# A change to a kernel

A Trainium2 kernel in Tile. Each change is traced through the code before it is run; then its result is given, and at the end why.

## The inputs

From the reference program:

~~~python
kernel_name = 'mk_decoder_postln_d1_seqx_r4_746a5a'
~~~

The reference program's inputs, by name, type and shape:

~~~text
x: float32 [16, 512, 256]
ctx_1024: float32 [16, 64, 256]
mask_BxS2_bf1: bool [16, 64]
L0_attn_Wq: float32 [256, 256]
L0_attn_bq: float32 [256]
L0_attn_Wk: float32 [2, 256, 256]
L0_attn_bk: float32 [2, 256]
L0_attn_Wv: float32 [2, 256, 256]
L0_attn_bv: float32 [2, 256]
L0_attn_Wo: float32 [256, 256]
L0_attn_bo: float32 [256]
L0_attn_ln_g: float32 [256]
L0_attn_ln_b: float32 [256]
L0_xattn_Wq: float32 [1024, 256]
L0_xattn_Wkv: float32 [2048, 256]
L0_xattn_Wout: float32 [256, 1024]
L0_xattn_b_out: float32 [256]
L0_ffn_router_w: float32 [8, 256]
L0_ffn_router_b: float32 [8]
L0_ffn_experts_inter: float32 [8, 256, 1024]
L0_ffn_experts_out: float32 [8, 1024, 256]
~~~

## The kernel

This version passes the check below. Parts that the changes do not touch are left out, as marked.

~~~python
from contextlib import ExitStack
import concourse.bass as bass
import concourse.tile as tile
from concourse import mybir
from concourse.bass import ds
from concourse.masks import make_identity
from concourse._compat import with_exitstack
FP = mybir.dt.float32
I32 = mybir.dt.int32
U8 = mybir.dt.uint8
AF = mybir.ActivationFunctionType
ALU = mybir.AluOpType
AX = mybir.AxisListType
PSUM = bass.MemoryType.PSUM
DRAM = bass.MemoryType.DRAM
P = 128
EPS = 1e-5
MASKED = -1e30
FLT_MIN = 2.0 ** -126
WAIT = "wait"
class Model:
    WIDE = {"PE": 0.25, "DVE": 0.15, "Activation": 0.15, "Pool": 0.15}
    def __init__(self, nc):
        self.nc, self.free, self.dma, self.took, self.end = nc, {}, 0.0, 0.0, 0.0
        self.made, self.used, self.slots, self.rows, self.seen = {}, {}, {}, P, 0
    def tile(self, name, key, bufs):
        q = self.slots.setdefault(key, [])
        at = 0.0
        if len(q) >= bufs:
            old = min(q, key=lambda n: self.used.get(n, (0.0, None))[0])
            q.remove(old)
            at = self.used.get(old, (0.0, None))[0]
        q.append(name)
        self.made[name] = self.used[name] = (at, None)
# ... lines 35 to 96 left out
class Pool:
    def __init__(self, model, pool, bufs):
        self.model, self.pool, self.bufs = model, pool, bufs
    def tile(self, shape, dtype, tag, name, **kw):
        t = self.pool.tile(shape, dtype, tag=tag, name=name, **kw)
        self.model.tile(t.name, (id(self.pool), tag), kw.get("bufs", self.bufs))
        return t
# ... lines 104 to 129 left out
):
    nc = tc.nc
    B, S, C = x.shape
    J = context.shape[1]
    NT = S // P
    NC = C // P
    K = attn_wk.shape[0]
    INNER = x_wq.shape[0]
    NH = 16
    HD = C // NH
    NP = INNER // P
    SCALE = (INNER // NH) ** -0.5
    STATE_SCALE = (1.0 / 1024.0) ** K
    E, _, FF = w_inter.shape
    NF = FF // P
    CAP = -(-(B * S) // E)
    HEAD_B = CAP // S
    GB = 2
    FIRST = 4
    QB = 4
    CX = C + E
    TB = 256
    outf = out.rearrange("b s c -> (b s) c")
    model = Model(nc)
    def pool(stack, name, bufs, **kw):
        return Pool(model, stack.enter_context(tc.tile_pool(name=name, bufs=bufs, **kw)), bufs)
    const = pool(ctx, "const", 1)
    small = pool(ctx, "small", 4)
    psp = pool(ctx, "psp", 8, space=PSUM)
    dram = ctx.enter_context(tc.tile_pool(name="dram", bufs=1, space=DRAM))
    def bank(name):
        return psp.tile([P, 512], FP, tag="ps", name=name)
    def scalar_first():
        model.run()
        pe, dve, act = (model.free.get(e, 0.0) for e in ("PE", "DVE", "Activation"))
        return max(act, pe) <= max(dve, pe)
    def evac(dst, src):
        if scalar_first():
            nc.scalar.copy(dst, src)
        else:
            nc.vector.tensor_copy(dst, src)
    def row(name, src, n):
        t = const.tile([P, n], FP, tag=name, name=name)
        nc.sync.dma_start(out=t, in_=src.partition_broadcast(P))
        return t
    def col(name, src):
        t = const.tile([P, NC], FP, tag=name, name=name)
        with nc.allow_non_contiguous_dma(reason="a small vector"):
            nc.sync.dma_start(out=t, in_=src.rearrange("(k p) -> p k", p=P))
        return t
    nc.scalar.preload_act_table_set("natural_log_exp_and_others")
    ident = const.tile([P, P], FP, tag="ident", name="ident")
    make_identity(nc, ident)
    eps = const.tile([P, 1], FP, tag="eps", name="eps")
    nc.gpsimd.memset(eps, EPS)
    not_last = const.tile([P, 1], FP, tag="not_last", name="not_last")
    nc.vector.tensor_scalar(not_last, ident[:, P - 1:P], -1.0, 1.0, ALU.mult, ALU.add)
    x2_head = const.tile([P, HEAD_B, NT, CX], FP, tag="x2_head", name="x2_head")
    w_all = const.tile([P, B * NT, E], FP, tag="w_all", name="w_all")
    NTT = B * NT
    n_i = const.tile([P, 1], I32, tag="n_i", name="n_i")
    x2_rest = dram.tile([(B - HEAD_B) * S, C], FP, tag="x2_rest", name="x2_rest")
    k_dram = dram.tile([B // GB, P, NP, GB * J], FP, tag="k_dram", name="k_dram")
    vo_dram = dram.tile([B, J, NH, CX], FP, tag="vo_dram", name="vo_dram")
    def transposed(dst, src, view=lambda t: t, ones=False):
        for cc in range(NC):
            ps = bank("ps_t")
            for t in range(NT):
                nc.tensor.transpose(ps[:, t * P:(t + 1) * P], src[:, t, cc * P:(cc + 1) * P], ident)
            v = view(dst[:, cc, :])
            if len(v.shape) > 2:
                ps = ps.rearrange("p (q n) -> p q n", n=P) if len(v.shape) == 3 else ps.rearrange(
                    "p (q t i) -> p q t i", q=NT, t=NT
                )
            if ones and cc == NC - 1:
                nc.vector.tensor_scalar(v, ps, not_last, ident[:, P - 1:P], ALU.mult, ALU.add)
            elif ones:
                nc.scalar.copy(v, ps)
            else:
                evac(v, ps)
    def to_blocks(src):
        xb = wk1.tile([P, NT, NC, NT, 32], FP, tag="xb", name="xb")
        for q in range(NT):
            nc.vector.transpose(
                xb[:, :, :, q, :].rearrange("p k c j -> p c k j"),
                src[:, q, :C].rearrange("p (c k j) -> p c k j", c=NC, j=32),
            )
            if q < NT - 1:
                yield 1.3
        return xb
    def from_blocks(dst, there):
        for k in range(NT):
            nc.scalar.dma_start(
                out=dst[k * 32:(k + 1) * 32].rearrange("i t c n -> i t (c n)"),
                in_=there[:, :, k, :].rearrange("t i n -> i t n"),
            )
    def moments(NT=NT):
        st = small.tile([P, NT, nc.vector.BN_STATS_DIM], FP, tag="bn_st", name="bn_st")
        return st, small.tile([P, NT, nc.vector.BN_AGGR_DIM], FP, tag="bn_mv", name="bn_mv")
    def moment(mm, t, src):
        nc.vector.bn_stats(mm[0][:, t, :], src[:, :C])
        nc.vector.bn_aggr(mm[1][:, t, :], mm[0][:, t, :])
    def normalized(dst, src, NT=NT, mm=None):
        rstd = small.tile([P, NT], FP, tag="rstd", name="rstd")
        if mm is None:
            mm = moments(NT)
            for t in range(NT):
                moment(mm, t, src(t))
        mv = mm[1]
        yield WAIT
        nc.scalar.activation(rstd, mv[:, :, 1], AF.Ln, bias=eps)
        nc.scalar.activation(rstd, rstd, AF.Exp, scale=-0.5)
        yield WAIT
        off = small.tile([P, NT], FP, tag="off", name="off")
        nc.vector.scalar_tensor_tensor(off, mv[:, :, 0], -1.0, rstd, ALU.mult, ALU.mult)
        yield WAIT
        for t in range(NT):
            nc.scalar.activation(
                dst[:, t, :], src(t), AF.Identity, bias=off[:, t:t + 1], scale=rstd[:, t:t + 1]
            )
    with ExitStack() as att:
        wp = pool(att, "wp", 1)
        wqT = wp.tile([P, NC, C], FP, tag="wqT", name="wqT")
        bq_cols = wp.tile([P, NC, P], FP, tag="bq_cols", name="bq_cols")
        bq_state = wp.tile([P, CX], FP, tag="bq_state", name="bq_state")
        m = wp.tile([P, NC, CX], FP, tag="m", name="m")
        wk = wp.tile([P, NC, K, C], FP, tag="wk", name="wk")
        wv = wp.tile([P, NC, K, C], FP, tag="wv", name="wv")
        bk_row = wp.tile([P, K, C], FP, tag="bk_row", name="bk_row")
        bv_row = wp.tile([P, K, C], FP, tag="bv_row", name="bv_row")
        nbk = wp.tile([P, K, NC], FP, tag="nbk", name="nbk")
        wo = wp.tile([P, NC, CX], FP, tag="wo", name="wo")
        xwq = wp.tile([P, NP, C], FP, tag="xwq", name="xwq")
        headmask = wp.tile([P, NC, P], FP, tag="headmask", name="headmask")
        gp = pool(att, "gp", 2)
        wk1 = pool(att, "wk1", 1)
        wk2 = pool(att, "wk2", 2)
        def load_gram_x(b, eng=nc.sync):
            t = gp.tile([P, NT, C + 1], FP, tag="gx", name="gx")
            nc.gpsimd.memset(t[:, :, C:], 1.0)
            pieces = 1 if 0 < b < FIRST else NT
            n_ = NT // pieces
            for i in range(pieces):
                if b < FIRST:
                    eng.dma_start(
                        out=t[:, i * n_:(i + 1) * n_, :C],
                        in_=x[b, i * n_ * P:(i + 1) * n_ * P, :].rearrange("(t p) c -> p t c", p=P),
                    )
                else:
                    eng.dma_start(
                        out=t[i * 32:(i + 1) * 32, :, :C],
                        in_=x[b, i * P:(i + 1) * P, :].rearrange("(q j) c -> j q c", j=32),
                    )
            return t
        gram_x = {0: load_gram_x(0)}
        early = wk1.tile([P, NC * GB * NP * P], FP, tag="kq", name="early")
# ... lines 286 to 290 left out
        def plus_identity(w):
            for cc in range(NC):
                d = slice(cc * P, (cc + 1) * P)
                nc.vector.tensor_add(w[:, cc, d], w[:, cc, d], ident)
        def key_weights():
            for k in range(K):
                nc.sync.dma_start(out=wk[:, :, k, :], in_=attn_wk[k].rearrange("(c p) d -> p c d", p=P))
            nc.sync.dma_start(out=rw, in_=router_w)
            for k in range(K):
                with nc.allow_non_contiguous_dma(reason="a small vector"):
                    nc.sync.dma_start(out=nbk[:, k, :], in_=attn_bk[k].rearrange("(c p) -> p c", p=P))
            for k in range(K):
                nc.sync.dma_start(out=bk_row[:, k, :], in_=attn_bk[k].partition_broadcast(P))
        def finish_key_weights():
            for k in range(K):
                plus_identity(wk[:, :, k, :])
            nc.vector.tensor_scalar_mul(nbk, nbk, float(S))
# ... lines 308 to 317 left out
        def rest_of_weights(sp):
# ... lines 319 to 323 left out
            bout = const.tile([P, CX], FP, tag="bout", name="bout")
# ... lines 325 to 330 left out
        def finish_weights():
            for k in range(K):
                plus_identity(wv[:, :, k, :])
            plus_identity(wq)
            cs["ready"] = True
        def router_columns(rw):
            rs = small.tile([E, 1], FP, tag="rs", name="rs")
            nc.vector.tensor_reduce(rs, rw, AX.X, ALU.add)
            nc.vector.tensor_scalar(rs, rs, -1.0 / C, 1.0 / C, ALU.mult, ALU.add)
            nc.vector.tensor_scalar(rw, rw, rs[:, 0:1], None, ALU.add)
            yield WAIT
            ps = bank("ps_rw")
            for cc in range(NC):
                nc.tensor.transpose(ps[:, cc * E:(cc + 1) * E], rw[:, cc * P:(cc + 1) * P], ident[:E, :E])
            nc.vector.tensor_copy(m[:, :, C:], ps[:, :NC * E].rearrange("p (k e) -> p k e", e=E))
# ... lines 346 to 371 left out
        BJ = B * J
        def load_context(sp, q):
            t = wk2.tile([P, 4, C], FP, tag="vo", name="cn", bufs=6)
            nc.sync.dma_start(
                out=t,
                in_=context.rearrange("b j c -> (b j) c")[q * 512:(q + 1) * 512, :].rearrange(
                    "(i p) c -> p i c", p=P
                ),
            )
            return t
        def load_wkv(sp, r4):
            t = wk2.tile([P, 4, C], FP, tag="vo", name="nat", bufs=6)
            nc.sync.dma_start(out=t, in_=x_wkv[r4 * 512:(r4 + 1) * 512, :].rearrange("(r p) c -> p r c", p=P))
            return t
        NG = 512 // (GB * J)
        held = {}
        def context_rows(r, q):
# ... lines 389 to 395 left out
            if r % 3 and r < NP:
                st = sp.tile([P, 2, CX], FP, tag="vst", name="stk", bufs=4)
                st = st.rearrange("p a c -> p (a c)")[:, :512]
            else:
                st = sp.tile([P, 512], FP, tag="st", name="st")
            evac(st, ps)
            return st
        def context_keys():
            cT = held["cT"] = sp.tile([P, NC, BJ], FP, tag="cT", name="cT", bufs=1)
            held["wT"] = {}
            def contexts(q, nat):
                yield from until(lambda: made(nat))
                transposed(cT[:, :, q * 512:(q + 1) * 512], nat)
                yield WAIT
            yield from contexts(0, nats.pop(0))
            for r4 in range(2 * NP // 4):
                nat = nats.pop(0)
                yield from until(lambda: made(nat))
                wT = held["wT"][r4] = sp.tile([P, NC, 512], FP, tag="wT", name="wT")
# ... lines 415 to 431 left out
            last = small.tile([P, NP], FP, tag="last", name="last", bufs=1)
            nc.vector.tensor_copy(last, xwq[:, :, C - 1])
            nc.vector.tensor_sub(xwq, xwq, last.unsqueeze(2).to_broadcast([P, NP, C]))
        def context_values(q):
            def times_wout(r, st):
                for g in range(NG):
                    vst = sp.tile([P, 2, CX], FP, tag="vst", name="vst", bufs=4)
# ... lines 439 to 461 left out
        def output_weights():
            xwoutT = held["xwoutT"] = sp.tile([P, NP, CX], FP, tag="xwoutT", name="xwoutT", bufs=1)
            for hf in range(2):
                nato = wk2.tile([P, NC, INNER // 2], FP, tag="vo", name="nato", bufs=6)
# ... lines 466 to 480 left out
                for i in range(NP // 2):
                    for oc in range(NC):
# ... lines 483 to 485 left out
                        )
                r = hf * NP // 2
                nc.vector.tensor_copy(
                    xwoutT[:, r:r + NP // 2, C:], ps[:, :NP // 2 * E].rearrange("p (r e) -> p r e", e=E)
                )
                yield
        def gram(b, u4):
            gx = gram_x.pop(b)
            yield from until(lambda: made(gx))
            ps = bank("ps_g")
            for t in range(NT):
# ... lines 497 to 504 left out
            g = gp.tile([P, 4, P], FP, tag="g", name="g", bufs=5)
# ... lines 506 to 508 left out
            nc.vector.tensor_copy(u4[:, 1, b % QB:b % QB + 1], ps[:, C + P + 1:C + P + 2])
            yield WAIT
            ps = bank("ps_gt")
            nc.tensor.transpose(ps[:, :P], g[:, 1, :], ident)
            evac(g[:, 3, :], ps[:, :P])
            grams[b] = g
            if b >= FIRST:
                yield WAIT
                xb = yield from to_blocks(gx)
                yield WAIT
                x_blocks[b] = dram.tile([NT, 32, NT, NC * P], FP, tag=f"x_blocks{b}", name="x_blocks")
                nc.scalar.dma_start(
                    out=x_blocks[b].rearrange("t i k n -> (t i) (k n)"), in_=xb.rearrange("p k c q j -> p (k c q j)")
                )
            if b + 2 < B:
                gram_x[b + 2] = load_gram_x(b + 2)
            yield WAIT
        def key_sums(u4):
            ps = bank("ps_ks")
            for k in range(K):
                for dc in range(NC):
                    o = (k * NC + dc) * QB
                    for cc in range(NC):
# ... lines 532 to 535 left out
            ks4 = gp.tile([P, K * NC, QB], FP, tag="ks4", name="ks4")
# ... lines 537 to 539 left out
            )
            return ks4
        def grams_of(bs):
            for b in bs:
                if b % QB == 0:
                    sums["u4"] = gp.tile([P, NC, QB], FP, tag="u4", name="u4")
                    sums[b // QB] = sums["u4"], []
                yield from gram(b, sums["u4"])
                if b % QB == QB - 1:
                    sums[b // QB][1].append(key_sums(sums["u4"]))
                    yield WAIT
        grams, sums, x_blocks = {}, {}, {}
        def load_x(b):
            t = wk1.tile([P, NT, CX], FP, tag="xt", name="xt")
            nc.sync.dma_start(out=t[:, :, :C], in_=x[b].rearrange("(t p) c -> p t c", p=P))
            return t
        def self_attention(b, done):
            xt = load_x(b)
            g, (u4, ks4) = grams.pop(b), (sums[b // QB][0], sums[b // QB][1][0])
            sk = wk1.tile([P, K, NC, P], FP, tag="sk", name="sk")
            xT = wk1.tile([P, NT, NC, P], FP, tag="xT", name="xT")
            if b >= FIRST:
                from_blocks(xT, x_blocks.pop(b))
            def g_times_wk(k):
                gk = wk1.tile([P, NC, C], FP, tag="gk", name="gk", bufs=2)
                for cc in range(NC):
                    ps = bank("ps_gk")
                    for j in range(NC):
                        blk = g[:, (0, 3)[j] if cc == 0 else (1, 2)[j], :]
                        nc.tensor.matmul(ps[:, :C], blk, wk[:, j, k, :], start=(j == 0), stop=(j == NC - 1))
                    nc.vector.scalar_tensor_tensor(
                        gk[:, cc], bk_row[:, k], u4[:, cc, b % QB:b % QB + 1], ps[:, :C], ALU.mult, ALU.add
                    )
                return gk
            def states(k, gk):
                ps = bank("ps_s")
                for dc in range(NC):
# ... lines 577 to 581 left out
                for dc in range(NC):
                    d = slice(dc * P, (dc + 1) * P)
                    nc.vector.scalar_tensor_tensor(
                        sk[:, k, dc, :], bv_row[:, k, d], ks4[:, k * NC + dc, b % QB:b % QB + 1], ps[:, d],
                        ALU.mult, ALU.add,
                    )
            gk0 = g_times_wk(0)
            yield
            gk1 = g_times_wk(1)
            yield WAIT
            states(0, gk0)
            yield
            states(1, gk1)
            finished["states"] = b + 1
            yield
            state = wk1.tile([P, NC, P], FP, tag="state", name="state")
            nc.vector.tensor_mul(state, sk[:, 0], sk[:, 1])
            nc.vector.scalar_tensor_tensor(state, state, STATE_SCALE, headmask, ALU.mult, ALU.mult)
            if b < FIRST:
                yield from until(lambda: made(xt))
                transposed(xT.rearrange("p t c n -> p c t n"), xt, lambda t: t)
            yield WAIT
            ps = bank("ps_m")
            for cc in range(NC):
                for dc in range(NC):
                    nc.tensor.matmul(
                        ps[:, cc * C + dc * P:cc * C + (dc + 1) * P], wqT[:, dc, cc * P:(cc + 1) * P],
                        state[:, dc, :], start=True, stop=True,
                    )
            nc.scalar.copy(m[:, :, :C], ps.rearrange("p (k c) -> p k c", k=NC))
            ps = bank("ps_b")
            for dc in range(NC):
                nc.tensor.matmul(
                    ps[:, dc * P:(dc + 1) * P], bq_cols[:, dc, :], state[:, dc, :], start=True, stop=True
                )
            nc.scalar.copy(bq_state[:, :C], ps[:, :C])
            yield WAIT
            yield from until(lambda: made(xT))
            z = wk1.tile([P, NT, CX], FP, tag="z", name="z")
            mm = moments()
            for t in range(NT):
                ps = bank("ps_o")
# ... lines 624 to 627 left out
                nc.vector.tensor_add(z[:, t, :], ps[:, :CX], bq_state)
                moment(mm, t, z[:, t, :])
                yield
            yield from normalized(z[:, :, :C], lambda t: z[:, t, :C], mm=mm)
            yield WAIT
            zT = wk1.tile([P, NC, S], FP, tag="xT", name="zT")
            for cc in range(NC):
                ps = bank("ps_zt")
                for t in range(NT):
                    nc.tensor.transpose(ps[:, t * P:(t + 1) * P], z[:, t, cc * P:(cc + 1) * P], ident)
                nc.scalar.activation(
                    zT[:, cc, :], ps, AF.Identity, bias=cs["shift"][:, cc:cc + 1], scale=cs["gain"][:, cc:cc + 1]
                )
            nc.gpsimd.tensor_copy(xt[:, :, C:], z[:, :, C:])
            nc.gpsimd.tensor_add(xt[:, :, :C], xt[:, :, :C], cs["bo"].unsqueeze(1).to_broadcast([P, NT, C]))
            yield WAIT
            mm = moments()
            for t in range(NT):
                ps = bank("ps_p")
                for cc in range(NC):
                    nc.tensor.matmul(
                        ps[:, :CX], zT[:, cc, t * P:(t + 1) * P], wo[:, cc, :], start=(cc == 0), stop=(cc == NC - 1)
                    )
                nc.vector.tensor_add(xt[:, t, :], ps[:, :CX], xt[:, t, :])
                moment(mm, t, xt[:, t, :])
                yield
            yield from until(lambda: finished["routing"] >= b - 1)
            x1 = wk2.tile([P, NT, CX], FP, tag="x1", name="x1")
            yield from normalized(x1, lambda t: xt[:, t, :], mm=mm)
            yield WAIT
            x1T = wk2.tile([P, NC, S], FP, tag="x1T", name="x1T")
            transposed(x1T, x1, lambda t: t.rearrange("p (t q i) -> p q t i", q=NT, t=NT), ones=True)
            yield WAIT
            nc.gpsimd.tensor_add(x1, x1, cs["bout"].unsqueeze(1).to_broadcast([P, NT, CX]))
            done[b] = x1, x1T
        group = {}
        def context_group(g):
            kT = wk1.tile([P, NP, GB * J], FP, tag="kT", name="kT")
            nc.sync.dma_start(out=kT, in_=k_dram[g])
            m8 = wk1.tile([P, GB, J], U8, tag="m8", name="m8")
            nc.sync.dma_start(out=m8, in_=mask[g * GB:(g + 1) * GB].partition_broadcast(P))
            mrow = wk1.tile([P, GB, J], FP, tag="mrow", name="mrow")
            nc.vector.tensor_copy(mrow, m8)
            nc.vector.tensor_scalar(mrow, mrow, -1.0, -MASKED, ALU.add, ALU.mult)
            nc.vector.tensor_scalar(mrow, mrow, ident[:, P - 1:P], None, ALU.mult)
            mb = mrow.unsqueeze(2).to_broadcast([P, GB, 4, J])
            kq = wk1.tile([P, NC, GB, NP, 2, J], FP, tag="kq", name="kq")
            for cc in range(NC):
                for r4 in range(NP // 4):
                    ps = [bank("ps_kq0"), bank("ps_kq1")]
                    for i in range(4):
                        r = r4 * 4 + i
                        for h in range(2):
                            q = slice(h * J, (h + 1) * J)
                            nc.tensor.matmul(
                                ps[h][:, i * P:(i + 1) * P], xwq[q, r, cc * P:(cc + 1) * P], kT[q, r, :],
                                start=True, stop=True,
                            )
                    for h in range(2):
                        dst = kq[:, cc, :, r4 * 4:r4 * 4 + 4, h, :]
                        src = ps[h].rearrange("p (i b j) -> p b i j", i=4, b=GB)
                        if cc == NC - 1:
                            nc.vector.tensor_add(dst, src, mb)
                        else:
                            nc.scalar.copy(dst, src)
            yield WAIT
            group[g] = kq
        def cross_attention(b, x1, x1T):
            bl = b % GB
            if bl == 0:
                yield from context_group(b // GB)
            kq = group[b // GB][:, :, bl].rearrange("p c r h j -> p c (r h j)")
            vos = []
            def load_vo():
                c = len(vos)
                t = wk2.tile([P, NH // 4, CX], FP, tag="vo", name="vo", bufs=6)
                h0 = c % 4 * NH // 4
                for q in range(P // 32):
                    nc.sync.dma_start(
                        out=t[q * 32:(q + 1) * 32], in_=vo_dram[b, c // 4 * 32:(c // 4 + 1) * 32, h0:h0 + NH // 4, :]
                    )
                vos.append(t)
            def load_first():
                yield from until(lambda: ("values", b // (B // 2)) in held)
                for _ in range(6):
                    load_vo()
            beside(cross_st, load_first())
            probsT = wk1.tile([P, 2 * NH, NT, 32], FP, tag="pT", name="pT")
            ready = []
            def exponentials(s, hf, halves):
                hs = slice(hf * 8, (hf + 1) * 8)
                nc.scalar.activation(s[:, hs, :], s[:, hs, :], AF.Exp, scale=SCALE)
                halves.append(hf)
                yield
            def softmax(t, s, halves):
                yield from until(lambda: len(halves) == 2 and made(s))
                sm = small.tile([P, NH], FP, tag="sm", name="sm")
                nc.vector.tensor_reduce(sm, s, AX.X, ALU.add)
                nc.vector.reciprocal(sm, sm)
                nc.gpsimd.tensor_mul(s, s, sm.unsqueeze(2).to_broadcast([P, NH, J]))
                yield WAIT
                nc.vector.transpose(probsT[:, :, t, :], s.rearrange("p h (a j) -> p (h a) j", a=2))
                ready.append(t)
            for t in range(NT):
                yield from until(lambda: len(ready) > t - 2)
                s = wk2.tile([P, NH, J], FP, tag="s", name="s")
                halves = []
                mx = small.tile([P, NH], FP, tag="mx", name="mx")
                for hf in range(2):
                    ps = bank("ps_sim")
                    for cc in range(NC):
                        nc.tensor.matmul(
                            ps, x1T[:, cc, t * P:(t + 1) * P], kq[:, cc, hf * 512:(hf + 1) * 512],
                            start=(cc == 0), stop=(cc == NC - 1),
                        )
                    hs = slice(hf * 8, (hf + 1) * 8)
                    sim = ps.rearrange("p (h j) -> p h j", j=J)
                    nc.vector.tensor_reduce(mx[:, hs], sim, AX.X, ALU.max)
                    nc.vector.tensor_sub(s[:, hs, :], sim, mx[:, hs].unsqueeze(2).to_broadcast([P, 8, J]))
                    model.run()
                    beside(cross_st, exponentials(s, hf, halves))
                    yield
                beside(cross_st, softmax(t, s, halves))
            yield from until(lambda: len(ready) == NT)
            yield from until(lambda: made(probsT))
            yield from until(lambda: len(vos) == 6 and made(*vos))
            ps = [bank("ps_x") for _ in range(NT)]
            for c in range(8):
                for i in range(NH // 4):
                    blk = (c % 4 * NH // 4 + i) * 2 + c // 4
                    for q in range(NT):
                        pq = slice(q * 32, (q + 1) * 32)
                        nc.tensor.matmul(
                            ps[q][:, :CX], probsT[pq, blk].rearrange("p t i -> p (t i)"), vos[c][pq, i, :],
                            start=(c == 0 and i == 0), stop=(c == 7 and i == NH // 4 - 1),
                        )
                if c < 2:
                    load_vo()
            for q in range(NT):
                nc.vector.tensor_add(x1[:, q, :], ps[q][:, :CX], x1[:, q, :])
            yield WAIT
        head_T = {}
        def routing(b, x1):
            x2 = x2_head[:, b] if b < HEAD_B else x1
            yield from normalized(x2, lambda t: x1[:, t, :])
            yield WAIT
            if b < HEAD_B:
                head_T[b] = ffn.tile([P, NC, S], FP, tag=f"head_T{b}", name="head_T", bufs=1)
                transposed(head_T[b], x2)
            yield
            w = w_all[:, b * NT:(b + 1) * NT, :]
            m = small.tile([P, NT], FP, tag="rm", name="rm")
            mbc = m.unsqueeze(2).to_broadcast([P, NT, E])
            nc.vector.tensor_add(w, x2[:, :, C:], cs["rb"].unsqueeze(1).to_broadcast([P, NT, E]))
            nc.vector.tensor_reduce(m, w, AX.X, ALU.max)
            nc.vector.tensor_sub(w, w, mbc)
            nc.scalar.activation(w, w, AF.Exp)
            yield WAIT
            nc.vector.tensor_reduce(m, w, AX.X, ALU.add)
            nc.vector.reciprocal(m, m)
            nc.vector.tensor_mul(w, w, mbc)
            if b >= HEAD_B:
                r0 = (b - HEAD_B) * S
                nc.sync.dma_start(out=x2_rest[r0:r0 + S, :].rearrange("(t p) c -> p t c", p=P), in_=x2[:, :, :C])
                yield from normalized(x2[:, :, :C], lambda t: x2[:, t, :C])
                nc.sync.dma_start(out=out[b].rearrange("(t p) c -> p t c", p=P), in_=x2[:, :, :C])
            yield
        def ranks():
            place = wk1.tile([P, 7, NTT, E], FP, tag="kq", name="ranks")
            consts = place[:, 6].rearrange("p t e -> p (t e)")
            ones, before = consts[:, :P], consts[:, P:2 * P]
            nc.gpsimd.memset(ones, 1.0)
            nc.gpsimd.affine_select(
                out=before, in_=ones, pattern=[[1, P]], compare_op=ALU.is_gt, fill=0.0,
                base=0, channel_multiplier=-1,
            )
            pos, tot, cum, nxt, start, rank = (place[:, i] for i in range(6))
            nc.vector.tensor_single_scalar(pos, w_all, FLT_MIN, ALU.is_ge)
            posf = pos.rearrange("p t e -> p (t e)")
            yield 0.6
            ps_tot = bank("ps_tot")
            nc.tensor.matmul(ps_tot, ones, posf, start=True, stop=True)
            ps_in = bank("ps_in")
            nc.tensor.matmul(ps_in, before, posf, start=True, stop=True)
            nc.vector.tensor_copy(tot.rearrange("p t e -> p (t e)"), ps_tot)
            nc.vector.tensor_copy(rank.rearrange("p t e -> p (t e)"), ps_in)
            yield 0.6
            src, s = tot, 1
            while s < NTT:
                nc.vector.tensor_copy(nxt[:, :s, :], src[:, :s, :])
                nc.vector.tensor_add(nxt[:, s:, :], src[:, s:, :], src[:, :NTT - s, :])
                src, nxt, s = nxt, (cum if src is tot else src), s * 2
                if s in (4, 16, 64):
                    yield 0.6
            nc.vector.tensor_sub(start, src, tot)
            nc.vector.tensor_add(rank, rank, start)
            rest = slice(HEAD_B * NT, NTT)
            nc.vector.scalar_tensor_tensor(
                w_all[:, rest], rank[:, rest], float(CAP), w_all[:, rest], ALU.is_lt, ALU.mult
            )
            NB = B - HEAD_B
            least = small.tile([P, NB], FP, tag="least", name="least", bufs=1)
            nc.vector.tensor_reduce(
                least, start.rearrange("p (b t) e -> p b t e", t=NT)[:, HEAD_B:, 0, :], AX.X, ALU.min
            )
            nc.vector.tensor_single_scalar(least, least, float(CAP), ALU.is_lt)
            n_f = small.tile([P, 1], FP, tag="n_f", name="n_f")
            nc.vector.tensor_reduce(n_f, least, AX.X, ALU.add)
            nc.vector.tensor_copy(n_i, n_f)
            yield 0.6
        def last_norm(b, t):
            y = wk1.tile([P, C], FP, tag=("z", "xt")[t % 2], name="y")
            yield WAIT
            yield from normalized(y.unsqueeze(1), lambda _: x2_head[:, b, t, :C], 1)
            yield WAIT
            nc.sync.dma_start(out=out[b, t * P:(t + 1) * P, :], in_=y)
        def experts():
            wi = wo_ = None
            yield from until(lambda: 0 in head_T and made(head_T[0]))
            for e in range(E):
                if e == 0:
                    wi = load_inter(e)
                    wo_ = load_outer(e)
                for n in range(CAP // TB):
                    b, t0 = divmod(n * TB // P, NT)
                    yield from until(lambda: b in head_T and made(head_T[b]))
                    hT = []
                    for f in range(NF):
                        ps = bank("ps_h")
                        for cc in range(NC):
                            nc.tensor.matmul(
                                ps[:, :TB], wi[:, cc, f * P:(f + 1) * P],
                                head_T[b][:, cc, t0 * P:t0 * P + TB], start=(cc == 0), stop=(cc == NC - 1),
                            )
                        h = ffn.tile([P, TB], FP, tag="hT", name="hT", bufs=12)
                        if scalar_first():
                            nc.scalar.activation(h, ps[:, :TB], AF.Relu)
                        else:
                            nc.vector.tensor_relu(h, ps[:, :TB])
                        hT.append(h)
                        yield
                    if n == CAP // TB - 1 and e + 1 < E:
                        wi = load_inter(e + 1)
                    yield from until(lambda: finished["routing"] > b)
                    for t in range(TB // P):
                        ps = bank("ps_e")
                        for f in range(NF):
                            nc.tensor.matmul(
                                ps[:, :C], hT[f][:, t * P:(t + 1) * P], wo_[:, f, :],
                                start=(f == 0), stop=(f == NF - 1),
                            )
# ... lines 879 to 881 left out
                        nc.vector.scalar_tensor_tensor(
                            acc, ps[:, :C], w_all[:, b * NT + t0 + t, e:e + 1], acc, ALU.mult, ALU.add
                        )
                        if e == E - 1:
                            beside(experts_st, last_norm(b, t0 + t))
                    if n == CAP // TB - 1 and e + 1 < E:
                        wo_ = load_outer(e + 1)
        def load_inter(e):
            t = ffn.tile([P, NC, FF], FP, tag="wi", name="wi", bufs=1)
            nc.sync.dma_start(out=t, in_=w_inter[e].rearrange("(c p) f -> p c f", p=P))
            return t
        def load_outer(e):
            t = ffn.tile([P, NF, C], FP, tag="wo_", name="wo_", bufs=1)
            nc.sync.dma_start(out=t, in_=w_out[e].rearrange("(f p) c -> p f c", p=P))
            return t
        class Stream:
            def __init__(self, gen):
                self.gen, self.ready, self.end = gen, 0.0, 0.0
            def plan(self, at, span, total):
                self.at, self.span, self.total, self.spent = at, span, total, 0.0
                return self
            def time(self):
                return self.at + self.span * self.spent / self.total
        streams = []
        def beside(st, gen):
            new = Stream(gen).plan(st.time(), 0.0, 1.0)
            new.ready = model.end
            streams.append(new)
        def weave():
            model.run()
            while streams:
                clock = model.free["PE"] = model.free.get("PE", 0.0)
                now = [st for st in streams if st.ready <= clock]
# ... lines 915 to 924 left out
                elif wait == WAIT:
                    st.ready = st.end
                else:
                    st.ready = clock + (wait or 0.0)
        def in_order(instructions):
            last = {}
            for ins in instructions:
                if ins.engine in (nc.tensor.engine, nc.vector.engine, nc.scalar.engine, nc.gpsimd.engine):
                    if ins.engine in last:
                        tc.add_manual_dep(
                            ins, last[ins.engine].name,
                            mybir.DependencyInfo(mybir.DependencyClass.NoSync, mybir.DependencyReason.DATA),
                            reason="in order",
                        )
                    last[ins.engine] = ins
        FFN = E * (CAP // TB) * (NF * 512 + TB // P * NF * 256) * 4 / 2400
        SETUP, STEP = 115.0, 78.0
        done, finished = {}, {"states": 0, "cross": 0, "routing": 0}
        def made(*tiles):
            return all(model.made[t.name][0] <= model.free["PE"] for t in tiles)
        def until(ready):
            while not ready():
                yield 0.5
        def all_grams():
            for b in range(B):
                if b >= QB:
                    grams_st.plan(SETUP + (b - QB - 0.8) * STEP, STEP, 2.9)
                yield from until(lambda: finished["states"] > b - 5)
                yield from grams_of([b])
                if b == 1:
                    yield from until(lambda: made(early, wk, nbk))
                    finish_key_weights()
                    yield from router_columns(rw)
                    yield
                if b == QB - 1:
                    cs.update(rest_of_weights(sp))
                    yield
                    yield from until(lambda: made(early, wo, wv))
                    finish_weights()
                    yield WAIT
                    yield from router_weights(sp)
        def all_self_attention():
            for b in range(B):
                self_st.plan(SETUP + (b - 1.6) * STEP, STEP, 16.5)
                yield from until(
                    lambda: b in grams and sums[b // QB][1] and "ready" in cs and made(grams[b], sums[b // QB][1][0])
                    and (b < FIRST or b in x_blocks and made(x_blocks[b]))
                )
                yield from self_attention(b, done)
        def all_context():
            yield from context_keys()
            yield from output_weights()
            yield from context_values(0)
            context_st.plan(SETUP + 0.1 * STEP, STEP, 28.0)
            yield from context_values(1)
        def all_cross_attention():
            for b in range(B):
                cross_st.plan(SETUP + b * STEP, STEP, 28.2 + (0 if b % GB else 4.0))
                yield from until(lambda: b in done)
                yield from cross_attention(b, *done[b])
                finished["cross"] = b + 1
        def all_routing():
            nonlocal ffn
            for b in range(B):
                routing_st.plan(SETUP + (b + 1) * STEP, STEP, 1.0)
                yield from until(lambda: finished["cross"] > b and ("values", 1) in held)
                if b == 0:
                    setup.close()
                    ffn = pool(att, "ffn", 1)
                yield WAIT
                yield from routing(b, done.pop(b)[0])
                finished["routing"] = b + 1
            routing_st.plan(0.0, 1.0, 100.0)
            yield from ranks()
        ffn = None
        setup = ExitStack()
        sp = pool(setup, "setup", 2)
        nats = [load(sp, q) for q in range(2) for load in (load_context, load_wkv)]
        gram_x[1] = load_gram_x(1)
        key_weights()
        cs = {}
        grams_st = Stream(all_grams()).plan(0.0, 40.0, QB * 2.9)
        context_st = Stream(all_context()).plan(5.0, SETUP - 15.0, 71.0)
        context_st.ready = 5.0
# ... lines 1009 to 1017 left out
        in_order(traced[first:])
    wfb = pool(ctx, "wfb", 2)
    fw = pool(ctx, "fw", 2)
    n = nc.values_load(n_i[0:1, 0:1], min_val=0, max_val=B - HEAD_B)
    def expert_weights(e):
        wi = wfb.tile([P, NC, FF], FP, tag="wib", name="wib")
        wo_ = wfb.tile([P, NF, C], FP, tag="wob", name="wob")
        nc.sync.dma_start(out=wi, in_=w_inter[e].rearrange("(c p) f -> p c f", p=P))
        nc.sync.dma_start(out=wo_, in_=w_out[e].rearrange("(f p) c -> p f c", p=P))
        return wi, wo_
    def expert(acc, xT, wi, wo_, wcol):
        hT = fw.tile([P, NF, S], FP, tag="hT", name="hT")
        for f in range(NF):
            ps = bank("ps_h")
            for cc in range(NC):
                nc.tensor.matmul(
                    ps, wi[:, cc, f * P:(f + 1) * P], xT[:, cc, :], start=(cc == 0), stop=(cc == NC - 1)
                )
            if f % 2:
# ... lines 1037 to 1046 left out
    with tc.For_i(0, n, 1) as i:
        acc = fw.tile([P, NT, C], FP, tag="acc", name="acc")
        nc.sync.dma_start(out=acc, in_=x2_rest[ds(i * S, S), :].rearrange("(t p) c -> p t c", p=P))
        wb = fw.tile([P, NT, E], FP, tag="wb", name="wb")
        nc.vector.tensor_copy(wb, w_all[:, ds(i * NT + HEAD_B * NT, NT), :])
        aT = fw.tile([P, NC, S], FP, tag="aT", name="aT")
# ... lines 1053 to 1056 left out
        y = fw.tile([P, NT, C], FP, tag="y", name="y")
# ... lines 1058 to 1062 left out
_INS = [
# ... lines 1064 to 1069 left out
_OUTS = [((16, 512, 256), "float32")]
def kernel(**inputs):
# ... lines 1072 to 1078 left out
    for name in _INS:
# ... lines 1080 to 1083 left out
        args.append(nc.dram_tensor(f"in_{name}_dram", a.shape, _mybir.dt.from_np(a.dtype), kind="ExternalInput").ap())
    for i, (shape, dtype) in enumerate(_OUTS):
        dt = _mybir.dt.from_np(_np.dtype(dtype))
        args.append(nc.dram_tensor(f"out_{i}_dram", shape, dt, kind="ExternalOutput").ap())
# ... lines 1088 to 1093 left out
~~~

## The check

Each version is built for the chip and then run in the instruction-level simulator with its race detector on. The run must end, and the outputs must be finite and agree with the reference within bounds. A version can fail by a data race, a semaphore race, a deadlock, NaN or inf, wrong values, a read of memory that it has not written, or a refusal by the build. The simulator fills memory that was never written with NaN and refuses most reads of bytes that still belong to an earlier tile. Tile gives a tile its slot at its first write; tiles of one tag take their slots in the order in which the code first writes them, while other ready work may be reordered; a deadlock over slots is found when the kernel is built.

## Change 1, to the kernel above

~~~diff
--- before.py
+++ after.py
@@ -182,6 +182,9 @@
     make_identity(nc, ident)
     eps = const.tile([P, 1], FP, tag="eps", name="eps")
     nc.gpsimd.memset(eps, EPS)
+    last_q = const.tile([P, 2], FP, tag="last_q", name="last_q")
+    nc.vector.tensor_reduce(last_q[:, 0:1], ident.rearrange("p (q i) -> p q i", i=32)[:, :, 31], AX.X, ALU.add)
+    nc.vector.tensor_scalar(last_q[:, 1:2], last_q[:, 0:1], -1.0, 1.0, ALU.mult, ALU.add)
     not_last = const.tile([P, 1], FP, tag="not_last", name="not_last")
     nc.vector.tensor_scalar(not_last, ident[:, P - 1:P], -1.0, 1.0, ALU.mult, ALU.add)
     x2_head = const.tile([P, HEAD_B, NT, CX], FP, tag="x2_head", name="x2_head")
@@ -207,7 +210,11 @@
                 nc.scalar.copy(v, ps)
             else:
                 evac(v, ps)
+    taken = []
     def to_blocks(src):
+        while taken:
+            yield 0.5
+        taken.append(src)
         xb = wk1.tile([P, NT, NC, NT, 32], FP, tag="xb", name="xb")
         for q in range(NT):
             nc.vector.transpose(
@@ -216,7 +223,15 @@
             )
             if q < NT - 1:
                 yield 1.3
+        yield WAIT
         return xb
+    def put_blocks(name, xb):
+        there = dram.tile([NT, 32, NT, NC * P], FP, tag=name, name=name)
+        nc.scalar.dma_start(
+            out=there.rearrange("t i k n -> (t i) (k n)"), in_=xb.rearrange("p k c q j -> p (k c q j)")
+        )
+        taken.clear()
+        return there
     def from_blocks(dst, there):
         for k in range(NT):
             nc.scalar.dma_start(
@@ -515,11 +530,7 @@
             if b >= FIRST:
                 yield WAIT
                 xb = yield from to_blocks(gx)
-                yield WAIT
-                x_blocks[b] = dram.tile([NT, 32, NT, NC * P], FP, tag=f"x_blocks{b}", name="x_blocks")
-                nc.scalar.dma_start(
-                    out=x_blocks[b].rearrange("t i k n -> (t i) (k n)"), in_=xb.rearrange("p k c q j -> p (k c q j)")
-                )
+                x_blocks[b] = put_blocks(f"x_blocks{b}", xb)
             if b + 2 < B:
                 gram_x[b + 2] = load_gram_x(b + 2)
             yield WAIT
@@ -651,15 +662,34 @@
                 nc.vector.tensor_add(xt[:, t, :], ps[:, :CX], xt[:, t, :])
                 moment(mm, t, xt[:, t, :])
                 yield
+            beside(self_st, scores_operand(b, xt, mm))
+        def scores_operand(b, xt, mm):
             yield from until(lambda: finished["routing"] >= b - 1)
             x1 = wk2.tile([P, NT, CX], FP, tag="x1", name="x1")
             yield from normalized(x1, lambda t: xt[:, t, :], mm=mm)
             yield WAIT
-            x1T = wk2.tile([P, NC, S], FP, tag="x1T", name="x1T")
-            transposed(x1T, x1, lambda t: t.rearrange("p (t q i) -> p q t i", q=NT, t=NT), ones=True)
-            yield WAIT
+            x1T = wk2.tile([P, NT, NC, P], FP, tag="x1T", name="x1T")
+            if b < FIRST:
+                transposed(
+                    x1T.rearrange("p t c n -> p c t n"), x1, lambda t: t.rearrange("p t (q i) -> p q t i", i=32),
+                    ones=True,
+                )
+                yield WAIT
+            else:
+                xb = yield from to_blocks(x1)
+                nc.scalar.activation(
+                    xb[:, NT - 1, NC - 1], xb[:, NT - 1, NC - 1], AF.Identity, bias=last_q[:, 0:1],
+                    scale=last_q[:, 1:2],
+                )
+                there = put_blocks(f"x1_blocks{b}", xb)
+                yield
+                yield from until(lambda: made(there))
+                from_blocks(x1T, there)
+                yield
+                yield from until(lambda: made(x1T))
             nc.gpsimd.tensor_add(x1, x1, cs["bout"].unsqueeze(1).to_broadcast([P, NT, CX]))
             done[b] = x1, x1T
+            finished["norms"] = b + 1
         group = {}
         def context_group(g):
             kT = wk1.tile([P, NP, GB * J], FP, tag="kT", name="kT")
@@ -737,7 +767,7 @@
                     ps = bank("ps_sim")
                     for cc in range(NC):
                         nc.tensor.matmul(
-                            ps, x1T[:, cc, t * P:(t + 1) * P], kq[:, cc, hf * 512:(hf + 1) * 512],
+                            ps, x1T[:, t, cc], kq[:, cc, hf * 512:(hf + 1) * 512],
                             start=(cc == 0), stop=(cc == NC - 1),
                         )
                     hs = slice(hf * 8, (hf + 1) * 8)
@@ -766,11 +796,17 @@
             for q in range(NT):
                 nc.vector.tensor_add(x1[:, q, :], ps[q][:, :CX], x1[:, q, :])
             yield WAIT
-        head_T = {}
+        head_T, first_expert, ffn = {}, [], None
         def routing(b, x1):
+            nonlocal ffn
             x2 = x2_head[:, b] if b < HEAD_B else x1
             yield from normalized(x2, lambda t: x1[:, t, :])
             yield WAIT
+            if b == 0:
+                yield from until(lambda: ("values", 1) in held)
+                setup.close()
+                ffn = pool(att, "ffn", 1)
+                first_expert.extend((load_inter(0), load_outer(0)))
             if b < HEAD_B:
                 head_T[b] = ffn.tile([P, NC, S], FP, tag=f"head_T{b}", name="head_T", bufs=1)
                 transposed(head_T[b], x2)
@@ -836,6 +872,7 @@
             nc.vector.tensor_copy(n_i, n_f)
             yield 0.6
         def last_norm(b, t):
+            yield from until(lambda: finished["norms"] == B)
             y = wk1.tile([P, C], FP, tag=("z", "xt")[t % 2], name="y")
             yield WAIT
             yield from normalized(y.unsqueeze(1), lambda _: x2_head[:, b, t, :C], 1)
@@ -846,8 +883,8 @@
             yield from until(lambda: 0 in head_T and made(head_T[0]))
             for e in range(E):
                 if e == 0:
-                    wi = load_inter(e)
-                    wo_ = load_outer(e)
+                    wi, wo_ = first_expert
+                    yield from until(lambda: made(wi, wo_))
                 for n in range(CAP // TB):
                     b, t0 = divmod(n * TB // P, NT)
                     yield from until(lambda: b in head_T and made(head_T[b]))
@@ -939,7 +976,7 @@
                     last[ins.engine] = ins
         FFN = E * (CAP // TB) * (NF * 512 + TB // P * NF * 256) * 4 / 2400
         SETUP, STEP = 115.0, 78.0
-        done, finished = {}, {"states": 0, "cross": 0, "routing": 0}
+        done, finished = {}, {"states": 0, "norms": 0, "cross": 0, "routing": 0}
         def made(*tiles):
             return all(model.made[t.name][0] <= model.free["PE"] for t in tiles)
         def until(ready):
@@ -984,19 +1021,14 @@
                 yield from cross_attention(b, *done[b])
                 finished["cross"] = b + 1
         def all_routing():
-            nonlocal ffn
             for b in range(B):
                 routing_st.plan(SETUP + (b + 1) * STEP, STEP, 1.0)
-                yield from until(lambda: finished["cross"] > b and ("values", 1) in held)
-                if b == 0:
-                    setup.close()
-                    ffn = pool(att, "ffn", 1)
+                yield from until(lambda: finished["cross"] > b)
                 yield WAIT
                 yield from routing(b, done.pop(b)[0])
                 finished["routing"] = b + 1
             routing_st.plan(0.0, 1.0, 100.0)
             yield from ranks()
-        ffn = None
         setup = ExitStack()
         sp = pool(setup, "setup", 2)
         nats = [load(sp, q) for q in range(2) for load in (load_context, load_wkv)]
~~~

### Trace

1. The diff, hunk by hunk.
- Hunk 1 adds the const tile `last_q` [128, 2] fp32. A `tensor_reduce` over a strided view of `ident` writes column 0, and a `tensor_scalar` writes column 1.
- Hunk 2 adds the Python list `taken` as a lock around tag "xb" (pool `wk1`, one slot), moves a `yield WAIT` into `to_blocks`, and adds `put_blocks`, which makes a DRAM tile, stores `xb` and clears the lock.
- Hunk 3 makes `gram` call `put_blocks`.
- Hunk 4 moves the tail of `self_attention` into the side stream `scores_operand`. `x1T` becomes [P, NT, NC, P]. For `b < FIRST` it is filled by `transposed` with a new view; otherwise by `to_blocks`, an activation on `xb`, DRAM tile `x1_blocks{b}` and `from_blocks`. It sets `finished["norms"]`.
- Hunk 5 changes the stationary operand to `x1T[:, t, cc]`.
- Hunks 6, 10 and 11 move the closing of `setup` and the opening of `ffn` into `routing`, and load expert 0 there.
- Hunk 7 makes `last_norm` wait for `finished["norms"] == B`.
- Hunk 8 makes `experts` take `first_expert`.
- Hunk 9 adds the key "norms".

2. Sizes. The output is (16, 512, 256), so B = 16, S = 512, C = 256, NT = 4, NC = 2, FIRST = 4. A bank is [128, 512] fp32.

3. Hunk 1, shapes. `ident.rearrange("p (q i) -> p q i", i=32)` is [128, 4, 32]. The index `[:, :, 31]` leaves [128, 4] with a step of 32 elements inside the partition. The reduce along X gives [128, 1], which matches `last_q[:, 0:1]`. The value is 1 on partitions 31, 63, 95 and 127 and 0 elsewhere; column 1 is one minus that. `make_identity` writes `ident` above, and both columns are written before the activation reads them. Both operands are SBUF on VectorE, which is legal.

4. Hunk 4, the path `b < FIRST`, first met at b = 0. `dst` is `x1T.rearrange("p t c n -> p c t n")`, shape [128, 2, 4, 128]. In `transposed`, `dst[:, cc, :]` is [128, 4, 128], dims (p, t, n). The view `"p t (q i) -> p q t i"` with i = 32 splits n into q = 4 and i = 32, so `v` is [128, 4, 4, 32], of rank 4. The line `if len(v.shape) > 2` then takes the second arm, `"p (q t i) -> p q t i", q=NT, t=NT`, and `ps` becomes [128, 4, 4, 32]. The shapes agree for `nc.scalar.copy` at cc = 0 and `tensor_scalar` at cc = 1.

5. Is the token order the old one? The old view put PSUM column q·128 + t·32 + i at column t·128 + q·32 + i of `x1T[:, cc, :]`, and the matmul read columns t·128 to t·128 + 127. The new view puts it at `x1T[:, t, cc, q*32 + i]`, and hunk 5 reads `x1T[:, t, cc]`, shape [128, 128], contiguous. For t = 2, q = 1, i = 5 both hold token 128 + 64 + 5 = 197 at position 37. The order is kept.

6. The block path, b = 4 to 15. The Trainium skill, VectorE: DVE Perf Modes, says the DVE transpose works on 32×32 blocks only. `x1[p, q, ·]` holds token q·128 + p. With p = a·32 + r, the transpose gives `xb[a*32 + j, k, c, q, r]` = token q·128 + a·32 + r, channel c·128 + k·32 + j. The store gives `there[a, j, k, (c q r)]`. `from_blocks` gives `dst[k*32 + j, a, c, q*32 + r]`. So `x1T[:, t, c, q*32 + r]` holds token q·128 + t·32 + r on partition channel − c·128, the same map as step 5. All four q are written, so `xb` is fully written.

7. The row of ones. The old code sets partition 127 of cc = 1, channel 255, to 1. In `xb` that is c = 1, k = 3, j = 31 for every a, which is `xb[:, 3, 1]` on partitions 31, 63, 95 and 127. The activation computes `scale·x + bias`: 0·x + 1 there and 1·x + 0 elsewhere. The operand is [128, 4, 32] in SBUF with [128, 1] pointers, updated in place. The result matches.

8. Does the lock hold tag "xb"? `taken.append` follows the loop with no yield between, and `taken.clear()` runs after the store is traced. The next `xb` is allocated only after its predecessor's last reader. Neither holder has an `until` between taking and clearing, so the lock is always released. The store, `from_blocks` and the matmuls are linked through pool tiles `xb`, `there` and `x1T`, the DRAM tile included, so Tile orders them by semaphores; queue order is not relied on.

9. Tag "xt", pool `wk1`, one slot. Previously the reads `normalized(x1, lambda t: xt[:, t, :], mm=mm)` were traced inside `self_attention(b)`, before `load_x(b + 1)`. Now `self_attention` returns at `beside(...)`, and `all_self_attention` goes on. Its `until` asks for grams, sums, `"ready" in cs` and `x_blocks`, not for `finished["norms"]`. So `load_x(b + 1)` can be traced before the reads of `xt` of b. That alone is not a fault: the load is a Sync DMA, `in_order` chains only the four compute engines, and the load waits for the release of the old `xt`.

10. Does a chained instruction stand between? `scores_operand(b)` first waits on `finished["routing"] >= b - 1`, and so does nothing in `self_attention(b + 1)`. For b = 0 and 1 the wait is met at once (0 ≥ −1, 0 ≥ 0), and the three yields of `normalized` pass early. For b = 2 it needs routing 0 finished. Routing 0 follows `cross_attention(0)`, planned at SETUP, and now also waits for `("values", 1) in held`. Meanwhile `self_attention(3)`, planned at SETUP + 1.4·STEP, is free to run. After `yield from until(lambda: made(xt))` it traces PE transposes of the new `xt`, since 3 < FIRST.

11. The cycle, if those transposes are traced before routing 0 ends. The PE transposes wait for the load of `xt` of 3. That load waits for the ScalarE activations that read `xt` of 2. `in_order` puts those behind ScalarE work traced earlier, such as `nc.scalar.copy(m[:, :, :C], ...)` of b = 3 or an `evac`, which waits on PE work queued behind the stuck transposes. `made(xt)` is no guard: `Model.tile` takes the `used` time of the old tile from instructions traced so far, which omit the untraced reads. For b ≥ 4 the same cycle needs `tensor_copy(xt[:, :, C:], ...)` of b + 1 traced ahead, much later in the body. The stream choice in `weave` is left out, so the trace order cannot be settled from the printed lines.

12. Tags of `small`, four slots. `mm` of b (tag "bn_mv") now lives until the delayed `normalized`. `self_attention(b + 1)` allocates two more and `routing` one or two. A fifth allocation before the read needs the same overtaking, with VectorE chained behind it.

13. Hunks 6 to 11. `setup.close()` still follows `("values", 1) in held`, and `ffn` opens before `load_inter(0)` and `head_T`. `first_expert` is filled before `head_T[0]` exists, which `experts` waits for. Tags "wi" and "wo_" keep their order. In `last_norm`, `y` on tag "xt" now waits until `finished["norms"] == 16`, after every read of the last `xt` is traced. That guard covers `last_norm` only. `x1T` stays 4096 bytes a partition and `last_q` adds 8 bytes of data.

14. Weighing. Layouts, values and operands close in steps 3 to 8. The open fault is a slot cycle on "xt", which the build would report. It depends on timing: routing b − 2 is planned at SETUP + (b − 1)·STEP, and `self_attention(b + 1)` starts at SETUP + (b − 0.6)·STEP. In steady state the wait is therefore met 0.4 of a step ahead. The thin spot is b = 2, where `context_values(1)` is planned to end near SETUP + 1.1·STEP, against a start at SETUP + 1.4·STEP with several yields before the transposes. By the plan the reads come first. The riskiest access is the delayed read of `xt`; no line forbids the overtaking, and only these `plan` times close it. The forecast is a narrow pass, with deadlock the alternative.

Verdict before the run: it passes the check (chance of passing: 55 in 100).

### Result

The version deadlocked.

~~~text
DeadlockException: Deadlock detected!
Tile kT_3820 (needed by I-3821, InstDMACopy from kernel.py::696) is waiting for a slot of tag 'kT' (without tag= or offset=, a tile's tag is its name) of pool 'wk1' (bufs=1); all of that tag's slots are held by kT_2477.
Tile m8_3822 (needed by I-3823, InstDMACopy from kernel.py::698) is waiting for a slot of tag 'm8' (without tag= or offset=, a tile's tag is its name) of pool 'wk1' (bufs=1); all of that tag's slots are held by m8_2479.
Tile xt_2125 (needed by I-2126, InstDMACopy from kernel.py::565) is waiting for a slot of tag 'xt' (without tag= or offset=, a tile's tag is its name) of pool 'wk1' (bufs=1); all of that tag's slots are held by xt_1386.
Tile vo_2266 (needed by I-2267, InstDMACopy from kernel.py::736) is waiting for a slot of tag 'vo' (without tag= or offset=, a tile's tag is its name) of pool 'wk2' (bufs=6); all of that tag's slots are held by vo_1844, vo_1849, vo_1854, vo_1859, vo_1864, vo_1869.
Tile wi_3120 (needed by I-3121, InstDMACopy from kernel.py::928) is waiting for a slot of tag 'wi' (without tag= or offset=, a tile's tag is its name) of pool 'ffn' (bufs=1); all of that tag's slots are held by wi_1983.
Tile wo__3215 (needed by I-3216, InstDMACopy from kernel.py::932) is waiting for a slot of tag 'wo_' (without tag= or offset=, a tile's tag is its name) of pool 'ffn' (bufs=1); all of that tag's slots are held by wo__1985.
Tile gx_2694 (needed by I-2696, InstDMACopy from kernel.py::294) is waiting for a slot of tag 'gx' (without tag= or offset=, a tile's tag is its name) of pool 'gp' (bufs=2); all of that tag's slots are held by gx_1318, gx_2050.
If the tiles on a line above must be live at the same time, raise bufs= for their tag or give some of them another tag.
  line 1120, in kernel: with _tile.TileContext(nc) as tc:
~~~

## Trying a fix

Step 11 found this cycle: `xt_2125` (likely batch 3) waits for `xt_1386` (batch 2), whose reads `scores_operand` traces later. The other lines are work stalled behind it. The repair must trace those reads before `load_x`, and keep waiting `last_norm` streams from overfilling `bn_mv`.

~~~diff
--- before.py
+++ after.py
@@ -566,4 +566,5 @@
             return t
         def self_attention(b, done):
+            yield from until(lambda: finished["rows"] >= b)
             xt = load_x(b)
             g, (u4, ks4) = grams.pop(b), (sums[b // QB][0], sums[b // QB][1][0])
@@ -668,4 +669,5 @@
             x1 = wk2.tile([P, NT, CX], FP, tag="x1", name="x1")
             yield from normalized(x1, lambda t: xt[:, t, :], mm=mm)
+            finished["rows"] = b + 1
             yield WAIT
             x1T = wk2.tile([P, NT, NC, P], FP, tag="x1T", name="x1T")
@@ -906,5 +908,7 @@
                     if n == CAP // TB - 1 and e + 1 < E:
                         wi = load_inter(e + 1)
-                    yield from until(lambda: finished["routing"] > b)
+                    yield from until(
+                        lambda: finished["routing"] > b and (e < E - 1 or finished["norms"] == B)
+                    )
                     for t in range(TB // P):
                         ps = bank("ps_e")
@@ -977,5 +981,5 @@
         FFN = E * (CAP // TB) * (NF * 512 + TB // P * NF * 256) * 4 / 2400
         SETUP, STEP = 115.0, 78.0
-        done, finished = {}, {"states": 0, "norms": 0, "cross": 0, "routing": 0}
+        done, finished = {}, {"states": 0, "rows": 0, "norms": 0, "cross": 0, "routing": 0}
         def made(*tiles):
             return all(model.made[t.name][0] <= model.free["PE"] for t in tiles)
~~~

`finished["rows"]` rises only after the last activation that reads `xt`, so the next load, and every chained use of it, is traced behind those reads, as before the change. The wait rests on routing of batch b - 2, which needs nothing from the next self attention. The last expert now starts its `last_norm` streams in small groups, within four `small` slots. The remaining risk is another timing-dependent order among `xb`, `x1T` and the left-out `weave` choice; no tile grows. Chance of passing: 77 in 100.

The patched version passed the check.

The run confirms that the edits together end the deadlock; no chip ran it. The first orders more than needed: `g_times_wk` and `states` do not use `xt`, yet can no longer be traced ahead of the delayed reads. So "must trace those reads before `load_x`" is too strict: by the printed lines a wait before the first chained use of the new `xt` would break the same cycle. The second answers a `bn_mv` risk that no message showed. It releases `TB // P` = 2 streams per chunk, but no printed line caps the total at "four `small` slots".

## Why change 1 failed

The deciding rule comes from `bufs=1` and `in_order`: no chained instruction that needs the next tile of a one-slot tag may be traced ahead of the old tile's last reads if those reads in turn wait for that instruction, through an engine's order or through data.

Before the change those reads stood inside `self_attention`, so the generator could not reach the next `load_x` first. The Sync load is not chained itself; the transposes that use it are. The message names tiles, not batches, and the stream choice in `weave` is left out, so the batch numbers 2 and 3 are inferred.

The Trainium skill, PSUM — Partial Sum Buffer, says ScalarE and VectorE queues are strict FIFO and matmuls keep program order.

On a chip. The build stops while the instructions are being ordered, so no program exists and nothing reaches a chip.

The trace in hindsight. Step 14 dismissed the cycle that steps 9 to 11 built: "By the plan the reads come first" and "only these `plan` times close it". It assumed that a plan time holds a stream back. The printed line `now = [st for st in streams if st.ready <= clock]` admits a stream by `ready`, not by `time()`, so, as far as the printed lines show, `self_attention(3)` can advance while streams planned earlier sit in a `WAIT` or an `until`. The 0.4 of a step is also measured to the planned start of routing; the rest of `routing` and three `WAIT`s of `normalized` still precede the reads.

Step 10's "now also waits for `("values", 1) in held`" is false: `all_routing` waited for it before. Step 11's "For b ≥ 4" leaves out b = 3, whose next batch already skips the transposes. Step 1 counts the second and third hunks of the diff as one and splits the last, so its numbers 3 to 10 run one low.

Step 12's "bn_mv" risk is not in the message. In the patched version the wait on `finished["rows"]` precedes both `moments()` calls of the next `self_attention`, which closes its share of that overtaking.

To carry over. When the last read of a tile moves into a side stream in a kernel that chains each engine in trace order, look for an explicit wait that keeps the first chained instruction that needs its slot again behind that read. A planned time is not such a wait.
